# A change to a kernel

A Trainium2 kernel in raw Bass. Each change is traced through the code before it is run; then its result is given, and at the end why.

## The inputs

From the reference program:

~~~python
kernel_name = 'mk_adj_ffn_d2_adj_r2_7bce83'
~~~

The reference program's inputs, by name, type and shape:

~~~text
x: float32 [128, 64, 256]
adj: float32 [128, 64, 64]
nodemask: float32 [128, 64]
L0_gnn_Wqk: float32 [256, 512]
L0_gnn_Wv: float32 [256, 256]
L0_ffn_wg: float32 [256, 8]
L0_ffn_bg: float32 [8]
L0_ffn_w1: float32 [8, 256, 512]
L0_ffn_w3: float32 [8, 256, 512]
L0_ffn_w2: float32 [8, 512, 256]
L1_gnn_W1: float32 [256, 256]
L1_gnn_b1: float32 [256]
L1_gnn_W2: float32 [256, 256]
L1_gnn_b2: float32 [256]
L1_gnn_W3: float32 [256, 256]
L1_gnn_b3: float32 [256]
L1_ffn_Wg: float32 [256, 16]
L1_ffn_bg: float32 [16]
L1_ffn_We: float32 [16, 256, 256]
L1_ffn_be: float32 [16, 256]
~~~

## The kernel

This version passes the check below. Parts that the changes do not touch are left out, as marked.

~~~python
from contextlib import ExitStack
import concourse.bass as bass
from concourse import mybir
from concourse.bass import IndirectOffsetOnAxis, ds
F32 = mybir.dt.float32
F32R = mybir.dt.float32r
I32 = mybir.dt.int32
U32 = mybir.dt.uint32
ALU = mybir.AluOpType
ACT = mybir.ActivationFunctionType
AX = mybir.AxisListType
P = 128
GRAPHS, NODES, D = 128, 64, 256
# ... lines 14 to 16 left out
GROUPS = TILES // GT
KD = D // P
E0, F0 = 8, 512
# ... lines 20 to 49 left out
class At:
    def __init__(self, h, parity, shift=0):
        self.n = 2 * h + parity + shift
        self.slot = (parity + shift) % 2
        self.used = h + (parity + shift) // 2
def straight(first, last, body):
    for k in range(first, last):
        body(k // 2, k % 2)
def looped(eng, first, last, body):
    with eng.Fori(first // 2, last // 2, 1) as h:
        body(h, 0)
        body(h, 1)
def program(nc, x, adjT, maskT, wqkT, wv, wg0, bg0, w1, w3, w2, gw, gb, wg1, bg1, we, be, const, out):
    ctx = ExitStack()
    with ctx:
        def sb(name, shape, dt=F32):
            return ctx.enter_context(nc.sbuf_tensor(name, shape, dt))
        def sem(name):
            return ctx.enter_context(nc.semaphore(name))
# ... lines 69 to 91 left out
        zero = sb("zero", [P, D])
# ... lines 93 to 155 left out
        logit = sb("logit", [P, TILES, E0])
        r_a = sb("r_a", [P, HT, E0])
        r_b = sb("r_b", [P, HT, E0])
        r_c = sb("r_c", [P, HT, E0])
        r_p = sb("r_p", [P, HT, E0])
        pick = sb("pick", [P, 2, HT, E0])
        both = sb("both", [P, HT, E0])
        top = sb("top", [P, 2, HT])
        r_k = sb("r_k", [P, HT])
        weight = sb("weight", [P, TILES, 2])
        slot_f = sb("slot_f", [P, HT])
        slot_i = sb("slot_i", [P, TILES, 2], I32)
        n_f = sb("n_f", [P, E0])
        n_i = sb("n_i", [P, E0], I32)
        n_end = sb("n_end", [P, E0])
        n_base = sb("n_base", [P, E0])
        tile_e = sb("tile_e", [1, max(PART_ITEMS), E0])
        tile_ef = sb("tile_ef", [1, max(PART_ITEMS)])
        pad_f = sb("pad_f", [P, E0])
        pad_ok = sb("pad_ok", [P, E0])
        pad_i = sb("pad_i", [P, 2, E0], I32)
        load_of = sb("load_of", [1, ITEMS], I32)
        used_at = sb("used_at", [1, LOADS], I32)
        n_used = sb("n_used", [1, E0])
        xg = sb("xg", [P, 2, GT, D])
        hrelu, n3 = xg[:, 0], xg[:, 1]
        slot_now = sb("slot_now", [P, 2, GT * 2], I32)
        m_T = sb("m_T", [P, KD, GT, 2])
        lg = sb("lg", [2 * GT, E1])
        lg_e = sb("lg_e", [2 * GT, E1])
        lg_k = sb("lg_k", [2 * GT, E1])
        lg_s = sb("lg_s", [2 * GT, 4])
        spread = sb("spread", [2 * GT, 2, GT])
        gate = sb("gate", [P, 2, GT])
        expert = sb("expert", [P, 2, GT], I32)
        bank = [ctx.enter_context(nc.psum_tensor(f"bank{i}", [P, 512], F32)) for i in range(8)]
        consts_in = sem("consts_in")
        early_in = sem("early_in")
        padded = sem("padded")
        x_copied = sem("x_copied")
        rank_read = sem("rank_read")
        wqk_in = sem("wqk_in")
        zeroed = sem("zeroed")
        mp_mm = sem("mp_mm")
        mp_ready = sem("mp_ready")
        raw_in = [sem(f"raw_in{w}") for w in range(3)]
        hi_in = [sem(f"hi_in{w}") for w in range(3)]
        lo_done = sem("lo_done")
        w_ready = sem("w_ready")
        rows_zeroed = sem("rows_zeroed")
        xin_in = [sem(f"xin_in{s}") for s in range(2)]
        adj_in = [sem(f"adj_in{s}") for s in range(2)]
        x1_out = [sem(f"x1_out{s}") for s in range(2)]
        n1_out = [sem(f"n1_out{s}") for s in range(2)]
        st1_done = sem("st1_done")
        pow1_done, pow2_done, pow3_done, pow4_done = (sem(f"pow{i}_done") for i in range(1, 5))
        mv1_done = sem("mv1_done")
        ve1_done = sem("ve1_done")
        rstd1_done = sem("rstd1_done")
        xn_done = sem("xn_done")
        st2_done = sem("st2_done")
        mv2_done = sem("mv2_done")
        ve2_done = sem("ve2_done")
        rstd2_done = sem("rstd2_done")
        n1_done = sem("n1_done")
        adj_masked = sem("adj_masked")
        tt_mm = sem("tt_mm")
        tt_ready = sem("tt_ready")
        uv_mm = sem("uv_mm")
        v_ready = sem("v_ready")
        w_dot = sem("w_dot")
        w_masked_done = sem("w_masked_done")
        w_row = sem("w_row")
        w_max_done = sem("w_max_done")
        w_sub_done = sem("w_sub_done")
        w_exp_done = sem("w_exp_done")
        w_sum_done = sem("w_sum_done")
# ... lines 233 to 308 left out
        SCATTER_FROM = 12
        SCATTER_TILES = ((0,), (1, 2), (3,))
        ROUTE_STEPS = (8, 9, 10, 11)
        X2_AT = FI + 41
        GATE_STEPS, EXP_AFTER = 10, 3
        blk = ctx.enter_context(nc.Block())
        def tokens4(t, g):
            return t[ds(g * (GT * P), GT * P), :].rearrange("(j p) n -> p j n", p=P)
        @blk.sync
        def _(sp):
            def load(dst, src, done):
                sp.dma_start(dst, src).then_inc(done, 16)
            def by_k(w):
                return w.rearrange("(k p) n -> p k n", p=P)
            load(wqk_stage, wqkT.rearrange("(h k p) n -> p h k n", h=2, p=P), wqk_in)
            load(xin[:, 0], tokens4(x, 0), xin_in[0])
            load(cst[:, :], const, early_in)
            load(mask[:, :], maskT, early_in)
            load(wv_sb[:, :, :], by_k(wv), early_in)
            sp.wait_ge(zeroed, 2)
            def load_adj(g, sems, free_sem, free_at):
                wait(sp, free_sem, free_at)
                for b in range(2):
                    rows = slice(b * NODES, (b + 1) * NODES)
                    sp.dma_start(adj_sb[rows, g.slot, :, rows],
                                 adjT[ds(g.n * (GT * 2), GT * 2), :, :]
                                 .rearrange("(j b) p n -> b p j n", b=2)[b]).then_inc(sems[g.slot], 16)
            def load_x(g):
                wait(sp, x_copied, g.n - 1)
                sp.sem_inc(sp_held, 1)
                wait(sp, xn_done, GT * (g.n - 1))
                sp.dma_start(xin[:, g.slot], tokens4(x, g.n)).then_inc(xin_in[g.slot], 16)
            def store_x1(g):
                sp.wait_ge(x1_done, g.n + 1)
                sp.dma_start(tokens4(x1_dram, g.n), x1[:, g.slot]).then_inc(x1_out[g.slot], 16)
# ... lines 344 to 359 stand in the diff
            for dst, src in (
                (wg0_sb[:, :, :], by_k(wg0)), (bg0_sb[:, :], bg0.partition_broadcast(P)),
                (gw_sb[:, 0], by_k(gw[0])), (gw_sb[:, 1], by_k(gw[1])), (gw_sb[:, 2], by_k(gw[2])),
                (gb_sb[:, 0], gb[0].partition_broadcast(P)), (gb_sb[:, 1], gb[1].partition_broadcast(P)),
                (gb_sb[:, 2], gb[2].partition_broadcast(P)),
                (wg1_sb[:, :, :], by_k(wg1)), (bg1_sb[:, :], bg1.partition_broadcast(2 * GT)),
            ):
                load(dst, src, consts_in)
# ... lines 368 to 378 stand in the diff
                             ).then_inc(xs_in[i.slot], 16)
            def store_rows(i, part):
                sp.wait_ge(y_ready, i.n + 1)
                sp.dma_start(ys_dram[part][ds((i.n - part * FI) * P, P), :], y_sb[:, i.slot]
                             ).then_inc(ys_out[i.slot], 16)
            def stage_f(load_part, store_part):
                def body(h, par):
                    load_rows(At(h, par), load_part)
                    store_rows(At(h, par, -4), store_part)
                return body
            def part_scattered(groups, part):
                for s in range(2):
                    sp.wait_ge(scattered[s], (groups // 2) * GT * 2 * 16)
                sp.wait_ge(padded, (part + 1) * E0 * 16)
            for s in range(2):
                sp.wait_ge(x1_out[s], 16 * GROUPS // 2)
                sp.wait_ge(n1_out[s], 16 * GROUPS // 2)
            sp.wait_ge(n1T_mm, 2 * GROUPS)
            def load_c(g):
                wait(sp, x3_done, g.n - 1)
                sp.dma_start(x2[:, g.slot], tokens4(x1_dram, g.n)).then_inc(x2_in[g.slot], 16)
            def load_adj_c(g):
                load_adj(g, adjc_in, a_mm[2], 2 * (g.n - 1))
            part_scattered(FG, 0)
            straight(0, 4, lambda h, par: load_rows(At(h, par), 0))
            straight(4, 6, stage_f(0, 0))
            looped(sp, 6, FI - 1, stage_f(0, 0))
            straight(FI - 1, FI, stage_f(0, 0))
            part_scattered(GROUPS, 1)
            straight(FI, FI + 4, stage_f(1, 0))
            straight(FI + 4, FI + 5, stage_f(1, 1))
            for par in range(2):
                load_c(At(0, par))
                load_adj_c(At(0, par))
            def load_we(h, par):
                e = 2 * h + par - (FI + 5)
                sp.dma_start(we_sb[:, ds(e * (KD * D), KD * D)].rearrange("p (k n) -> p k n", k=KD),
                             we[ds(e, 1), :, :].rearrange("e (k p) n -> p (e k) n", p=P)).then_inc(we_in, 16)
            def stage_f_we(h, par):
                stage_f(1, 1)(h, par)
                load_we(h, par)
            looped(sp, FI + 5, FI + 5 + E1, stage_f_we)
            looped(sp, FI + 5 + E1, ITEMS, stage_f(1, 1))
            straight(ITEMS, ITEMS + 4, lambda h, par: store_rows(At(h, par, -4), 1))
            def store_out(g):
                sp.wait_ge(out_done, g.n + 1)
                sp.dma_start(tokens4(out, g.n), outc).then_inc(out_out, 16)
            def stage_c(nxt2, nxt, prev):
                def body(h, par):
                    if nxt:
                        load_adj_c(At(h, par, 1))
                    if nxt2:
                        load_c(At(h, par, 2))
                    if prev:
# ... lines 433 to 436 left out
            looped(sp, 4, GROUPS - 2, stage_c(True, True, True))
            straight(GROUPS - 2, GROUPS - 1, stage_c(False, True, True))
            straight(GROUPS - 1, GROUPS + 1, stage_c(False, False, True))
            sp.wait_ge(out_out, 16 * GROUPS)
            for s in range(2):
                sp.wait_ge(n1_out[s], 16 * GROUPS // 2)
                sp.wait_ge(ys_out[s], 16 * ITEMS // 2)
        @blk.gpsimd
        def _(pool):
            pool.memset(adj_sb, 0.0).then_inc(zeroed, 1)
            pool.memset(zero[:, :], 0.0).then_inc(zeroed, 1)
# ... lines 448 to 476 left out
                        pool.indirect_dma_start(xs_dram[part], IndirectOffsetOnAxis(ap=at, axis=0),
                                                xg[:, q.slot, j], None).then_inc(scattered[q.slot], 16)
            def matrix(w, e):
                src = (w1, w3, w2)[w]
                return src[ds(e, 1), :, :].rearrange("e (k p) n -> p (e k) n", p=P)
            def as_rows(part, w):
                return part.rearrange("p (k n) -> p k n", n=(F0, F0, D)[w])
            def load_raw(e):
                for w in range(3):
                    pool.dma_start(as_rows(w_raw[w], w), matrix(w, e)).then_inc(raw_in[w], 16)
            def in_ring(t, w, slot):
                at = slot * WEIGHTS + w * KD * F0
                return t[:, at:at + KD * F0]
            def load_hi(e, slot):
                for w in range(3):
                    pool.dma_start(as_rows(in_ring(w_hi, w, slot), w), matrix(w, e)).then_inc(hi_in[w], 16)
            def split(q, slot, w):
                pool.wait_ge(raw_in[w], 16 * (q + 1))
                pool.wait_ge(hi_in[w], 16 * (q + 1))
                pool.sem_inc(pool_held, 1)
                pool.tensor_tensor(in_ring(w_lo, w, slot), w_raw[w], in_ring(w_hi, w, slot).bitcast(F32),
                                   ALU.subtract).then_inc(lo_done, 1)
                if w == 2:
                    pool.wait_ge(lo_done, 3 * (q + 1))
                    pool.sem_inc(w_ready, 1)
            def prepare(q, e, slot, more=True):
                used = pool.value_load(used_at[0:1, ds(q - 2, 1)], min_val=1, max_val=ITEMS + 1)
                pool.wait_ge(y_mm, used)
                pool.sem_inc(pool_held, 1)
                load_hi(e, slot)
                for w in range(3):
                    split(q, slot, w)
                if more:
                    load_raw(e + 1 if isinstance(e, int) and e < E0 - 1 else 0 if isinstance(e, int) else e + 1)
            def pad(part):
                for e in range(E0):
                    at = pad_i[:, part, e:e + 1].bitcast(U32)
                    pool.indirect_dma_start(xs_dram[part], IndirectOffsetOnAxis(ap=at, axis=0),
                                            zero[:, :], None).then_inc(padded, 16)
            def stage_a(nxt, prev, scat):
                def body(h, par):
                    if scat:
                        q = At(h - SCATTER_FROM // 2, par)
                        load_for_scatter(At(h - SCATTER_FROM // 2, par, 1)) if scat == 1 else None
                        scatter(q, 0, 0)
                    if nxt:
                        rsqrt(At(h, par, 1), mv1, mv1_done, ve1, ve1_done, rstd1, pow1_done, shift1, rstd1_done)
                    if scat:
                        scatter(q, 1, 0)
                    if prev:
                        rsqrt(At(h, par, -1), mv2, mv2_done, ve2, ve2_done, rstd2, pow2_done, shift2, rstd2_done)
                    if scat:
                        scatter(q, 2, 0)
                return body
            straight(-1, 0, stage_a(True, False, 0))
            straight(0, 1, stage_a(True, False, 0))
            for e in range(2):
                load_raw(e)
                load_hi(e, e)
                for w in range(3):
                    straight(1 + 3 * e + w, 2 + 3 * e + w, stage_a(True, True, 0))
                    split(e, e, w)
            load_raw(2)
            straight(7, 8, stage_a(True, True, 0))
            looped(pool, 8, SCATTER_FROM, stage_a(True, True, 0))
# ... lines 542 to 552 stand in the diff
            def second(more):
                def body(h, par):
                    if more:
                        load_for_scatter(At(h, par, 1))
                    for turn in range(3):
                        scatter(At(h, par), turn, 1)
                return body
            for q in range(2, 2 + (GROUPS - FG) // 2):
                g = FG + 2 * (q - 2)
                straight(g, g + 1, second(True))
                straight(g + 1, g + 2, second(g + 2 < GROUPS))
                prepare(q, q, q % 2)
            for q in range(2 + (GROUPS - FG) // 2, E0):
                prepare(q, q, q % 2)
            for q in (E0, E0 + 1):
                prepare(q, q - E0, q % 2)
            def gather_y(g, part):
                wait(pool, x2_done, g.n - 1)
                pool.wait_ge(slots_copied, GROUPS + g.n)
                pool.sem_inc(pool_held, 1)
                copy_slots(g)
                pool.wait_ge(slots_copied, GROUPS + g.n + 1)
                pool.sem_inc(pool_held, 1)
                for j in range(GT):
                    for c in range(2):
                        at = slot_now[:, g.slot, 2 * j + c:2 * j + c + 1].bitcast(U32)
                        pool.indirect_dma_start(yg[:, g.slot, j, c], None, ys_dram[part],
                                                IndirectOffsetOnAxis(ap=at, axis=0)).then_inc(yg_in[g.slot], 16)
            def gather_be(g):
                pool.wait_ge(expert_ready, g.n + 1)
                wait(pool, out_done, g.n)
                pool.sem_inc(pool_held, 1)
                for j in range(GT):
                    pool.indirect_dma_start(beg[:, j], None, be,
                                            IndirectOffsetOnAxis(ap=expert[:, g.slot, j:j + 1].bitcast(U32),
# ... lines 588 to 590 left out
            def stage_c(nxt2, nxt, cur, prev, part=0):
                def body(h, par):
                    if nxt2:
                        gather_y(At(h, par, 2), part)
                    if prev:
                        gather_be(At(h, par, -1))
                    if nxt:
                        norm2(At(h, par, 1))
                    if cur:
# ... lines 600 to 620 left out
            looped(pool, FG - 2, GROUPS - 2, stage_c(True, True, True, True, 1))
# ... lines 622 to 625 left out
        def _(act):
# ... lines 627 to 636 left out
            def copy_tt(g, j):
                t = g.n * GT + j
                act.wait_ge(tt_mm, t + 1)
                wait(act, uv_mm, t + 1 - GT)
                act.activation(tt[:, j].rearrange("p a k n -> p (a k n)"), bank[0][:, :], ACT.Copy
                               ).then_inc(tt_ready, 1)
# ... lines 643 to 652 left out
                act.activation(x1[:, g.slot].rearrange("p j n -> p (j n)"),
                               xin[:, g.slot].rearrange("p j n -> p (j n)"), ACT.Copy).then_inc(x_copied, 1)
            def norm_rows(dst, src, rstd, shift):
                return [act.activation(dst[:, j], src[:, j], ACT.Identity, scale=rstd[:, j:j + 1],
                                       bias=shift[:, j:j + 1]) for j in range(GT)]
            def norm_x(g):
                act.wait_ge(rstd1_done, g.n + 1)
                wait(act, tt_mm, GT * (g.n - 1))
                wait(act, w_dot, GT * (g.n - 1))
                for ins in norm_rows(xn[:, g.slot], xin[:, g.slot], rstd1, shift1):
                    ins.then_inc(xn_done, 1)
            def norm_x1(g):
                act.wait_ge(rstd2_done, g.n + 1)
                wait(act, n1_out[g.slot], 16 * g.used)
                wait(act, n1T_mm, 2 * (g.n - 1))
                norm_rows(n1[:, g.slot], x1[:, g.slot], rstd2, shift2)[-1].then_inc(n1_done, 1)
            def exp_w(g):
                act.wait_ge(w_sub_done, g.n + 1)
                act.activation(w_exp[:, :, :], w_sub[:, :, :], ACT.Exp).then_inc(w_exp_done, 1)
            def copy_n1T(g, pair):
                act.wait_ge(n1T_mm, 2 * g.n + pair + 1)
                wait(act, logit_mm, g.n)
                act.activation(n1T[:, 2 * pair:2 * pair + 2].rearrange("p j k n -> p (j k n)"),
                               bank[1][:, :], ACT.Copy).then_inc(n1T_ready, 1)
            def copy_logit(g):
                act.wait_ge(logit_mm, g.n + 1)
                act.sem_inc(act_held, 1)
                act.activation(logit[:, ds(g.n * GT, GT), :].rearrange("p j e -> p (j e)"),
                               bank[7][:, 0:GT * E0], ACT.Copy).then_inc(logit_ready, 1)
            def route_exps(part, k):
                act.wait_ge(route_exp, 6 * part + 2 * k + 1)
                act.activation(r_b[:, 0:PART_T[part], :], r_a[:, 0:PART_T[part], :], ACT.Exp
                               ).then_inc(route_exp, 1)
            def stage_a(nxt, cur, prev, last, route=None):
                def body(h, par):
# ... lines 688 to 705 stand in the diff
                    if cur:
                        copy_v(g, 2)
                        copy_x(g)
                    if route is not None:
                        route_exps(0, route)
                    if cur:
                        copy_v(g, 3)
                    if nxt:
# ... lines 714 to 721 stand in the diff
            copy_tt(At(0, 0), 0)
            straight(0, 1, stage_a(True, True, False, False))
            straight(1, 2, stage_a(True, True, True, False))
            straight(2, 4, stage_a(True, True, True, True))
            looped(act, 4, ROUTE_STEPS[0], stage_a(True, True, True, True))
            for k in range(3):
                straight(ROUTE_STEPS[k], ROUTE_STEPS[k] + 1, stage_a(True, True, True, True, k))
            straight(ROUTE_STEPS[3], ROUTE_STEPS[3] + 1, stage_a(True, True, True, True))
            straight(ROUTE_STEPS[3] + 1, GROUPS - 1, stage_a(True, True, True, True))
            straight(GROUPS - 1, GROUPS, stage_a(False, True, True, True))
            straight(GROUPS, GROUPS + 1, stage_a(False, False, True, True))
            straight(GROUPS + 1, GROUPS + 2, stage_a(False, False, False, True))
            for k in range(3):
                route_exps(1, k)
            for s in range(2):
                act.wait_ge(x1_out[s], 16 * GROUPS // 2)
                act.wait_ge(n1_out[s], 16 * GROUPS // 2)
            def gelu(i):
                act.wait_ge(w1_mm, i.n + 1)
                wait(act, h_done, i.n - 1)
                act.activation(g_sb[:, i.slot], bank[2 + i.slot][:, :], ACT.Gelu).then_inc(gelu_done, 1)
            def hi_h(i):
                act.wait_ge(hsT_mm, i.n + 1)
                wait(act, y_mm, i.n)
                act.activation(hsT_hi[:, i.slot], bank[0][:, :], ACT.Copy).then_inc(hsT_hi_ready, 1)
            def hi_x(i):
                act.wait_ge(xsT_mm, i.n + 1)
                wait(act, w3_mm, i.n - 1)
                act.activation(xsT_hi[:, i.slot], bank[1][:, 0:D], ACT.Copy).then_inc(xsT_hi_ready, 1)
            def stage_f(first, second, third):
                def body(h, par):
                    if third:
                        hi_h(At(h, par, -2))
                    if first:
                        hi_x(At(h, par))
# ... lines 757 to 762 left out
            looped(act, 4, ITEMS, stage_f(True, True, True))
            straight(ITEMS, ITEMS + 1, stage_f(False, True, True))
            straight(ITEMS + 1, ITEMS + 2, stage_f(False, False, True))
            def norm_x2(g):
                act.wait_ge(rstd3_done, g.n + 1)
                wait(act, a_mm[0], 2 * (g.n - 1))
                norm_rows(n2[:, g.slot], x2[:, g.slot], rstd1, shift1)[-1].then_inc(n2_done, 1)
            def norm_x3(g):
                act.wait_ge(rstd4_done, g.n + 1)
                wait(act, n3T_mm, 2 * g.n)
                norm_rows(n3, x3[:, g.slot], rstd2, shift2)[-1].then_inc(n3_done, 1)
            norm_x2(At(0, 0))
            for s in range(2):
                act.wait_ge(scattered[s], 2 * GT * 16 * GROUPS // 2)
            def copy_a(g, layer, pair):
                act.wait_ge(a_mm[layer], 2 * g.n + pair + 1)
                act.activation(hT[:, 2 * pair:2 * pair + 2].rearrange("p j k n -> p (j k n)"),
                               bank[pair][:, :], ACT.Copy).then_inc(a_ready[layer], 1)
            def relu(g, layer, pair):
                act.wait_ge(b_added[layer], 2 * g.n + pair + 1)
                act.activation(hrelu[:, 2 * pair:2 * pair + 2], hsum[:, 2 * pair:2 * pair + 2],
                               ACT.Relu).then_inc(relu_done[layer], 1)
            def copy_n3T(g, pair):
                act.wait_ge(n3T_mm, 2 * g.n + pair + 1)
                wait(act, out_mm, 2 * (g.n - 1) + pair + 1)
                wait(act, m_done, g.n)
                for b in range(2):
                    ins = act.activation(
                        n3z[:, 2 * pair:2 * pair + 2, :, b, b * NODES:(b + 1) * NODES],
                        bank[4 + pair].rearrange("p (j k n) -> p j k n", j=2, k=KD)
                        [:, :, :, b * NODES:(b + 1) * NODES], ACT.Copy)
                ins.then_inc(n3z_ready, 1)
            def exp_lg(g):
                act.wait_ge(gate_step, GATE_STEPS * g.n + EXP_AFTER)
                act.activation(lg_e[:, :], lg_k[:, :], ACT.Exp, accum_out=lg_s[:, 2:3]).then_inc(lg_exp, 1)
            def stage_c(nxt, cur, prev):
                def body(h, par):
                    g, gp = At(h, par), At(h, par, -1)
# ... lines 801 to 806 stand in the diff
                    if cur:
                        relu(g, 0, 1)
                    if prev:
                        copy_n3T(gp, 1)
                    if cur:
                        copy_a(g, 1, 0)
                        copy_a(g, 1, 1)
                        relu(g, 1, 0)
                        relu(g, 1, 1)
                    if prev:
                        exp_lg(gp)
                    if cur:
                        copy_a(g, 2, 0)
# ... lines 820 to 827 stand in the diff
            straight(1, 4, stage_c(True, True, True))
            looped(act, 4, GROUPS - 2, stage_c(True, True, True))
            straight(GROUPS - 2, GROUPS - 1, stage_c(True, True, True))
            straight(GROUPS - 1, GROUPS, stage_c(False, True, True))
            straight(GROUPS, GROUPS + 1, stage_c(False, False, True))
        @blk.tensor
        def _(pe):
            pe.wait_ge(wqk_in, 16)
            pe.wait_ge(early_in, 16 * EARLY)
            for b in range(KD):
                for k in range(KD):
                    mm = pe.matmul(bank[b][:, 0:D], wqk_stage[:, 1, k, b * P:(b + 1) * P],
                                   wqk_stage[:, 0, k, :], start=(k == 0), stop=(k == KD - 1))
                mm.then_inc(mp_mm, 1)
            pe.wait_ge(mp_ready, 2)
            def adj_and_transposes(g, j):
                t = g.n * GT + j
                pe.wait_ge(adj_masked, t + 1)
                pe.wait_ge(xn_done, t + 1)
                wait(pe, tt_ready, t)
                for k in range(KD):
                    pe.matmul(bank[0][:, k * P:(k + 1) * P], xn[:, g.slot, j, k * P:(k + 1) * P],
                              adj_sb[:, g.slot, j], start=True, stop=True)
                for k in range(KD):
                    mm = pe.transpose(bank[0][:, D + k * P:D + (k + 1) * P],
                                      xn[:, g.slot, j, k * P:(k + 1) * P], ident)
                mm.then_inc(tt_mm, 1)
            def u_and_v(g, j):
                t = g.n * GT + j
                pe.wait_ge(tt_ready, t + 1)
                wait(pe, w_dot, t - 1)
                wait(pe, v_ready, t - 1)
                for k in range(KD):
                    pe.matmul(bank[2 + j % 2][:, 0:D], tt[:, j, 0, k], mp[:, k], start=(k == 0), stop=(k == KD - 1))
                for k in range(KD):
# ... lines 863 to 870 left out
                pe.wait_ge(w_prob_done, g.n + 1)
                pe.matmul(bank[6][:, P:P + GT], w_prob[:, :, :].rearrange("j g n -> j (g n)"),
                          ident[0:GT, 0:GT], start=True, stop=True).then_inc(p_mm, 1)
            def n1_transposes(g, pair):
                pe.wait_ge(n1_done, g.n + 1)
                wait(pe, n1T_ready, 2 * g.n + pair)
                for j in range(2):
                    for k in range(KD):
                        mm = pe.transpose(bank[1][:, (j * KD + k) * P:(j * KD + k + 1) * P],
                                          n1[:, g.slot, 2 * pair + j, k * P:(k + 1) * P], ident)
                mm.then_inc(n1T_mm, 1)
            def logits(g):
                pe.wait_ge(n1T_ready, 2 * g.n + 2)
                wait(pe, logit_ready, g.n)
                for j in range(GT):
                    for k in range(KD):
                        mm = pe.matmul(bank[7][:, j * E0:(j + 1) * E0], n1T[:, j, k], wg0_sb[:, k],
                                       start=(k == 0), stop=(k == KD - 1))
                mm.then_inc(logit_mm, 1)
            def route_counts(part):
                pe.wait_ge(both_ready, part + 1)
                wait(pe, logit_ready, (ROUTE_STEPS[3] - 2, GROUPS)[part])
                n = PART_T[part] * E0
                a = both[:, 0:PART_T[part], :].rearrange("p t e -> p (t e)")
                pe.matmul(bank[7][:, 0:n], const_of("ones"), a, start=True, stop=True).then_inc(counts_mm, 1)
            def route_ranks(part):
                pe.wait_ge(counts_read, part + 1)
                n = PART_T[part] * E0
                a = both[:, 0:PART_T[part], :].rearrange("p t e -> p (t e)")
                pe.matmul(bank[7][:, 0:n], const_of("before"), a, start=True, stop=True).then_inc(ranks_mm, 1)
            def stage_a(nxt, cur, prev, last, route=False):
                def body(h, par):
                    g1, g, gp, gl = (At(h, par, d) for d in (1, 0, -1, -2))
                    if cur:
                        adj_and_transposes(g, 1)
# ... lines 906 to 924 stand in the diff
                        route_ranks(0)
                    if nxt:
                        adj_and_transposes(g1, 0)
                    if route:
                        pe.wait_ge(rank_read, 1)
                    if last:
                        logits(gl)
                return body
            adj_and_transposes(At(0, 0), 0)
            straight(0, 1, stage_a(True, True, False, False))
            straight(1, 2, stage_a(True, True, True, False))
            pe.wait_ge(consts_in, 16 * CONSTS)
            straight(2, 4, stage_a(True, True, True, True))
            looped(pe, 4, ROUTE_STEPS[3] - 1, stage_a(True, True, True, True))
            straight(ROUTE_STEPS[3] - 1, ROUTE_STEPS[3], stage_a(True, True, True, True))
            straight(ROUTE_STEPS[3], ROUTE_STEPS[3] + 1, stage_a(True, True, True, True, True))
            straight(ROUTE_STEPS[3] + 1, GROUPS - 1, stage_a(True, True, True, True))
            straight(GROUPS - 1, GROUPS, stage_a(False, True, True, True))
            straight(GROUPS, GROUPS + 1, stage_a(False, False, True, True))
            straight(GROUPS + 1, GROUPS + 2, stage_a(False, False, False, True))
            route_counts(1)
            route_ranks(1)
            pe.wait_ge(routed, 2)
            pe.sem_inc(y_mm, 1)
            def rows_transposes(i):
                pe.wait_ge(xs_in[i.slot], 16 * (i.used + 1))
                wait(pe, xsT_ready, i.n)
                for k in range(KD):
                    mm = pe.transpose(bank[1][:, k * P:(k + 1) * P], xs[:, i.slot, k * P:(k + 1) * P], ident)
                mm.then_inc(xsT_mm, 1)
            def three_passes(to, hi, lo, w_columns, depth):
                n = to.shape[1]
                for a, w in ((hi, w_hi), (hi, w_lo), (lo, w_hi)):
                    for k in range(depth):
                        mm = pe.matmul(to, a[:, k * P:(k + 1) * P], w[:, ds(w_columns + k * n, n)],
# ... lines 960 to 1001 left out
            looped(pe, 4, ITEMS, stage_f(True, True, True))
# ... lines 1003 to 1066 left out
            def stage_c(cur, prev):
                def body(h, par):
                    g, gp = At(h, par), At(h, par, -1)
                    if cur:
                        times_adj(g, 0)
                        times_w(g, 0)
                    if prev:
                        n3_transposes(gp)
                    if cur:
                        times_adj(g, 1)
                        times_w(g, 1)
                    if prev:
                        graph_logits(gp)
                    if cur:
                        times_adj(g, 2)
                        times_w(g, 2, (0,))
                    if prev:
                        spread_gate(gp)
                    if cur:
                        times_w(g, 2, (1,))
                    if prev:
                        graph_expert(gp, 0)
                        graph_expert(gp, 1)
# ... lines 1090 to 1094 left out
            looped(pe, 4, GROUPS, stage_c(True, True))
            straight(GROUPS, GROUPS + 1, stage_c(False, True))
        @blk.vector
        def _(dve):
# ... lines 1099 to 1161 left out
            class Route:
# ... lines 1163 to 1238 left out
                def places(self):
# ... lines 1240 to 1259 left out
                    dve.tensor_tensor(used_at[:, self.part * E0:(self.part + 1) * E0], n_used[:, :],
                                      const_of(f"last{self.part}", 1), ALU.max).then_inc(routed, 1)
# ... lines 1262 to 1264 left out
            def stage_a(nxt, cur, prev, route=None):
                def body(h, par):
                    g1, g, gp = (At(h, par, d) for d in (1, 0, -1))
                    if prev:
                        mask_w(gp)
                    if nxt:
                        stats_x(g1)
                    if prev:
                        sub_max(gp)
                    if cur:
                        dot_w(g, 0)
                    if prev:
                        prob(gp)
                    if cur:
                        dot_w(g, 1)
                    if prev:
                        add_x1(gp)
                    if cur:
                        dot_w(g, 2)
                    if route is not None:
                        route0.piece(route)
                    if prev:
                        stats_x1(gp)
                    if cur:
                        dot_w(g, 3)
                    if route == 3:
                        route0.piece(4)
                return body
# ... lines 1293 to 1295 left out
            looped(dve, 4, ROUTE_STEPS[0], stage_a(True, True, True))
# ... lines 1297 to 1353 left out
            looped(dve, 8, X2_AT, stage_f(True, True, True))
            add_x2(At(0, 0), 0)
            add_x2(At(0, 0), 1)
            looped(dve, X2_AT, X2_AT + 2, stage_f(True, True, True))
            stats_x2(At(0, 0))
            looped(dve, X2_AT + 2, ITEMS, stage_f(True, True, True))
# ... lines 1360 to 1431 left out
            def stage_c(nxt, cur, prev):
                def body(h, par):
                    g1, g, gp = (At(h, par, d) for d in (1, 0, -1))
                    if cur:
                        add_bias(g, 0)
                    if nxt:
                        add_x2(g1, 0)
                    if prev:
                        graph_sum(gp)
                    if cur:
                        add_bias(g, 1)
                    if prev:
                        graph_gate(gp)
                    if nxt:
                        add_x2(g1, 1)
                    if prev:
                        take_gate(gp)
                    elif nxt:
                        stats_x2(g1)
                    if cur:
                        add_bias(g, 2)
                    if nxt and prev:
                        stats_x2(g1)
                    if cur:
                        add_x3(g)
                        stats_x3(g)
                    if prev:
                        finish(gp)
# ... lines 1460 to 1466 left out
            looped(dve, 4, GROUPS - 2, stage_c(True, True, True))
# ... lines 1468 to 1470 left out
def shape_constants():
# ... lines 1472 to 1484 left out
    for part in range(2):
        put(f"restart{part}", np.arange(E0 * PART_T[part]) % PART_T[part] != 0)
        put(f"last{part}", (np.arange(E0) == E0 - 1) * (1 + sum(PART_ITEMS[0:part + 1])))
# ... lines 1488 to 1526 left out
~~~

## The check

Each version is built for the chip and then run in the instruction-level simulator with its race detector on. The run must end, and the outputs must be finite and agree with the reference within bounds. A version can fail by a data race, a semaphore race, a deadlock, NaN or inf, wrong values, a read of memory that it has not written, or a refusal by the build. The simulator fills memory that was never written with NaN and refuses most reads of bytes that still belong to an earlier tile.

## Change 1, to the kernel above

~~~diff
--- before.py
+++ after.py
@@ -344,16 +344,17 @@
             def store_n1(g):
                 sp.wait_ge(n1_done, g.n + 1)
                 sp.dma_start(tokens4(n1_dram, g.n), n1[:, g.slot]).then_inc(n1_out[g.slot], 16)
-            def stage_a(nxt2, nxt, prev):
+            def stage_a(nxt2, nxt, prev, last):
                 def body(h, par):
-                    g1, g0 = At(h, par, 1), At(h, par, -1)
                     if nxt:
+                        g1 = At(h, par, 1)
                         load_adj(g1, adj_in, tt_mm, GT * (g1.n - 1))
+                    if last:
+                        store_n1(At(h, par, -2))
                     if nxt2:
                         load_x(At(h, par, 2))
                     if prev:
-                        store_x1(g0)
-                        store_n1(g0)
+                        store_x1(At(h, par, -1))
                 return body
             load_adj(At(0, 0), adj_in, tt_mm, 0)
             load_x(At(0, 1))
@@ -368,11 +369,12 @@
             for part, end in enumerate(PART_ITEMS):
                 sp.dma_start(xs_dram[part][(end - MOST_PAD) * P:end * P, :].rearrange("(i p) n -> p i n", p=P),
                              zero[:, :].unsqueeze(1).to_broadcast([P, MOST_PAD, D])).then_inc(rows_zeroed, 16)
-            straight(0, 1, stage_a(True, True, False))
-            straight(1, 2, stage_a(True, True, True))
-            looped(sp, 2, GROUPS - 2, stage_a(True, True, True))
-            straight(GROUPS - 2, GROUPS - 1, stage_a(False, True, True))
-            straight(GROUPS - 1, GROUPS + 1, stage_a(False, False, True))
+            straight(0, 1, stage_a(True, True, False, False))
+            straight(1, 2, stage_a(True, True, True, False))
+            looped(sp, 2, GROUPS - 2, stage_a(True, True, True, True))
+            straight(GROUPS - 2, GROUPS - 1, stage_a(False, True, True, True))
+            straight(GROUPS - 1, GROUPS + 1, stage_a(False, False, True, True))
+            straight(GROUPS + 1, GROUPS + 2, stage_a(False, False, False, True))
             def load_rows(i, part):
                 wait(sp, xsT_mm, i.n - 1)
                 sp.dma_start(xs[:, i.slot], xs_dram[part][ds((i.n - part * FI) * P, P), :]
@@ -542,11 +544,11 @@
             pool.wait_ge(routed, 1)
             pool.wait_ge(rows_zeroed, 2 * 16)
             load_for_scatter(At(0, 0))
-            pad(0)
             straight(SCATTER_FROM, GROUPS - 1, stage_a(True, True, 1))
             straight(GROUPS - 1, GROUPS + 1, stage_a(False, True, 1))
             straight(GROUPS + 1, SCATTER_FROM + FG - 1, stage_a(False, False, 1))
             straight(SCATTER_FROM + FG - 1, SCATTER_FROM + FG, stage_a(False, False, 2))
+            pad(0)
             pool.wait_ge(routed, 2)
             load_for_scatter(At(FG // 2, 0))
             pad(1)
@@ -688,18 +690,21 @@
                     g1, g, gp, gl = (At(h, par, d) for d in (1, 0, -1, -2))
                     if cur:
                         copy_tt(g, 1)
+                    if last:
+                        norm_x1(gl)
+                    if cur:
                         copy_v(g, 0)
-                    if last:
-                        copy_n1T(gl, 0)
                     if prev:
                         exp_w(gp)
                     if cur:
                         copy_tt(g, 2)
                         copy_v(g, 1)
                     if last:
+                        copy_n1T(gl, 0)
+                    if cur:
+                        copy_tt(g, 3)
+                    if last:
                         copy_n1T(gl, 1)
-                    if cur:
-                        copy_tt(g, 3)
                     if nxt:
                         norm_x(g1)
                         mask_adj(g1)
@@ -714,8 +719,6 @@
                         copy_tt(g1, 0)
                     if last:
                         copy_logit(gl)
-                    if prev:
-                        norm_x1(gp)
                 return body
             mask_adj(At(0, 0))
             norm_x(At(0, 0))
@@ -801,6 +804,9 @@
                     if cur:
                         copy_a(g, 0, 0)
                         copy_a(g, 0, 1)
+                    if prev:
+                        norm_x3(gp)
+                    if cur:
                         relu(g, 0, 0)
                     if prev:
                         copy_n3T(gp, 0)
@@ -820,8 +826,6 @@
                         copy_a(g, 2, 1)
                     if nxt:
                         norm_x2(At(h, par, 1))
-                    if cur:
-                        norm_x3(g)
                 return body
             act.wait_ge(n3z_zeroed, 1)
             straight(0, 1, stage_c(True, True, False))
@@ -906,19 +910,20 @@
                         u_and_v(g, 0)
                     if prev:
                         w_to_rows(gp)
-                    if last:
-                        n1_transposes(gl, 0)
                     if cur:
                         adj_and_transposes(g, 2)
                         u_and_v(g, 1)
                     if route:
                         route_counts(0)
+                    if last:
+                        n1_transposes(gl, 0)
+                    if cur:
+                        adj_and_transposes(g, 3)
                     if prev:
                         p_to_columns(gp)
                     if last:
                         n1_transposes(gl, 1)
                     if cur:
-                        adj_and_transposes(g, 3)
                         u_and_v(g, 2)
                         u_and_v(g, 3)
                     if route:
~~~

### Trace

**Step 1. The hunks in diff order.**
- Sync `stage_a`: gains `last`. `store_n1` moves from group n-1 to n-2 and ahead of `load_x`; `store_x1` stays at n-1 (n1, x1, `n1_out`, `x1_out`).
- Sync driver: adds trip `GROUPS + 1`.
- Pool: `pad(0)` moves from before the scatter stages to after them (`xs_dram[0]`, `padded`).
- Act `stage_a`: `norm_x1` moves from the end of the stage (gp) to after `copy_tt(g, 1)` of the next stage (gl). `copy_n1T(gl, 0)` moves after `copy_v(g, 1)`, and `copy_n1T(gl, 1)` after `copy_tt(g, 3)` (bank 1, rstd2, shift2, n1, n1T).
- Act `stage_c`: `norm_x3` moves from the end of the stage (g) to after `copy_a(g, 0, 1)` of the next (gp) (n3, rstd2, x3).
- PE `stage_a`: `n1_transposes(gl, 0)` moves after `u_and_v(g, 1)` and `route_counts`; `adj_and_transposes(g, 3)` now precedes `p_to_columns` and `n1_transposes(gl, 1)` (banks 0, 1, 6, 7).

**Step 2. Are all groups still stored and normalised?** GROUPS is 16 (8192 rows, 128 per tile, GT 4). On sync, `last` holds in stages 2 to 17, so `store_n1` covers groups 0 to 15. `prev` holds in stages 1 to 16, so `store_x1` covers 0 to 15. Act's printed trips have `last` in stages 2 to 17, giving `norm_x1` 0 to 15. `At(h, par, -2)` gives n = 2h+par-2, slot par, used h-1. At stage 2, used is 0 and n1 is written freely. At stage 4 group 2 has used 1 and waits for 16, which is `store_n1(0)`. Stage 17 waits for `n1_out[1]` at 16*7, satisfied by group 13. Final totals 16*8 per slot match.

**Step 3. Does sync deadlock in stage g?** The order is `load_adj(g+1)` (tt_mm 4g, from stage g-1), `store_n1(g-2)` (n1_done g-1), `load_x(g+2)` (x_copied g+1, xn_done 4(g+1)), `store_x1(g-1)`. n1_done g-1 comes from Act stage g, second item. That item needs `rstd2_done` for g-2, from Pool stage g-1 after DVE `stats_x1(g-2)` in DVE stage g-1; nothing there needs sync's stage g. The input xin of group g+1, needed by `norm_x(g1)` in Act stage g, was loaded in sync stage g-1. `load_adj(g+1)` stands before the new wait. No cycle on sync.

**Step 4. PE and Act walked together, middle stage g.**
PE: adj1, uv0, w_to_rows, adj2, uv1, n1T0, adj3, p, n1T1, uv2, uv3, adj(g+1,0), logits.
Act: tt1, norm_x1, v0, exp_w, tt2, v1, n1T0 copy, tt3, n1T1 copy, norm_x, mask_adj, v2, copy_x, v3, tt(g+1,0), logit copy.
- adj2 waits `tt_ready` for tt1: first on Act. 
- exp_w needs `sub_max` after w_to_rows, which stands before adj2. 
- n1T0 needs norm_x1, second on Act, and `n1T_ready` 2(g-2), finished last stage. 
- copy_n1T0 stands before tt3; n1T0 stands before adj3, and adj3's `tt_ready` is tt2, ahead of the copy. 
- p waits `w_prob_done`: DVE prob needs exp_w (earlier on Act) and `dot_w(g, 0)` (uv0, earlier on PE). 
- n1T1 needs `n1T_ready` 2(g-2)+1, the copy just made; Act meanwhile does tt3, whose adj3 is already issued. 
- uv2 waits w_dot and v_ready at t-1, dots and copies of tile (g,0); uv3 those of (g,1), with tt3 done. DVE reaches dot 1 after prob.
- `copy_n1T` waits `logit_mm` g-2, the preceding stage's logits.
Every wait points backwards.

**Step 5. Tail and route stages.** Stage 16: Act norm_x1(14), exp_w(15), copies; PE w_to_rows(15), n1T0, p, n1T1. Stage 17 has only the group 15 items. Both run through. In stage 11 `route_counts(0)` now precedes n1T0; it still precedes uv2 as before and waits `both_ready` 1 and `logit_ready` 9. Logits of group 8 are issued in stage 10, so 9 is reachable without n1T of group 9. The producer of `both_ready` is in left-out lines; nothing of n1T(9) can feed it before logits(9), which stands after the rank read.

**Step 6. Can rstd2 be rewritten under the later `norm_x1`?** The later read is the obvious danger: rstd2 and shift2 have no slot, and `rsqrt` takes no consumer semaphore. Pool rewrites them for group n after `mv2` from `stats_x1(n)` in DVE stage n+1. On DVE `prob(n)` precedes it and requires `exp_w(n)`. On Act stage n+1, `norm_x1(gl)` with gl = n-1 stands before `exp_w(gp)`. The Trainium skill states that ScalarE's queue is strict FIFO, so the exponent's completion follows those reads. The chain closes at `exp_w(gp)`.

**Step 7. x1 and n1 bytes.** `norm_x1(g-2)` reads x1 in the same slot that `copy_x(g)` writes, later in the same stage on the same engine. Its store, `store_x1(g-2)`, is in sync stage g-1; `copy_x`'s wait is in a left-out line, but neither side of it moved. n1 is guarded by `n1_out` and `n1T_mm` 2(n-1), both still inside `norm_x1`. Readers of `n1_dram` start at Pool stage 12 with group 0, and their waits are left out; the stores carry the same semaphore and counts.

**Step 8. PSUM.** Bank 1 alternates n1T pair and copy through `n1T_mm`/`n1T_ready`. Bank 0 is held by `tt_ready`. Bank 6's p matmul only moved later; the next w_to_rows follows DVE's masking, itself after `add_x1`. Bank 7 is untouched.

**Step 9. `pad(0)` late.** It reads `pad_i[:, 0]`, and `pad_i` has a part dimension, so part 1's routing need not overwrite it. Scatter does not need it unless a left-out line waits on `padded`; the visible waits are `part_scattered`'s. Sync waits for 128 before loading rows, and `pad(0)` is issued before any `prepare`, whose `y_mm` waits depend on those rows. No hang.

Could `pad(1)` fill the 128? The two pads are now close, separated by `routed` 2 and one scatter load, with no printed wait for `padded` on Pool. The Trainium skill warns that DMAs in flight on one semaphore can fill a count early. Earlier, the scatters and any waits on them lay between the pads; those waits are in left-out lines. Both pads use the same Pool queue with increments in issue order, and neither version prints an explicit wait for `pad(0)`. By the skill's warning the hazard stays open on paper; this is the least certain place.

**Step 10. `stage_c`.** `norm_x3(gp)` runs in stages 1 to 16, groups 0 to 15. In stage g it follows `copy_a(g, 0, *)`, which needs `times_adj(g, 0)`, first on PE; `n3_transposes(gp)` comes after `times_w(g, 0)`, so PE waits for something Act can reach. `rstd4_done` comes from DVE's `stats_x3(g-1)`, at the end of DVE stage g-1, ahead of `finish`. The wait `n3T_mm` 2(g-1) is met by stage g-1's transposes. rstd2 for g is rewritten after `stats_x3(g)`, which needs `add_bias(g, 2)`, hence `copy_a(g, 2)`, later on Act than `norm_x3(gp)`. x3 has two slots, the next writer of that slot being `add_x3(g+1)`, a stage later. `norm_x2` uses rstd1, so the new place of `norm_x3` touches nothing of it.

**Step 11. Weighing.** No cycle, lost group or unguarded buffer appears in the printed lines. The riskiest new access is the later read of rstd2 in `norm_x1(gl)`, closed by its place ahead of `exp_w(gp)`. What remains is the shared `padded` count, a possible semaphore race. The forecast is a pass.

Verdict before the run: it passes the check (chance of passing: 80 in 100).

### Result

The version failed with a semaphore race.

~~~text
SemaphoreRace: Pool (I-1101) increments semaphore 102:padded from 128 to 144 and is not ordered after SP (I-211)'s wait for it >= 128, which can be met by Pool (I-1072) (incremented it to 16), Pool (I-1075) (incremented it to 32), Pool (I-1078) (incremented it to 48), Pool (I-1081) (incremented it to 64), Pool (I-1084) (incremented it to 80), Pool (I-1087) (incremented it to 96), Pool (I-1090) (incremented it to 112), Pool (I-1093) (incremented it to 128) and also by Pool (I-1075) (incremented it to 32), Pool (I-1078) (incremented it to 48), Pool (I-1081) (incremented it to 64), Pool (I-1084) (incremented it to 80), Pool (I-1087) (incremented it to 96), Pool (I-1090) (incremented it to 112), Pool (I-1093) (incremented it to 128) and this update: on hardware the wait may pass after either.
~~~

## Trying a fix

Step 9 found it: SP's wait for `padded` >= 128 counts the eight increments of `pad(0)`, and the increment from 128 to 144 is the first of `pad(1)`, ordered after neither. Pool must wait for the full 128 immediately before `pad(1)`; `pad(0)` may stay late.

~~~diff
--- before.py
+++ after.py
@@ -552,4 +552,5 @@
             pool.wait_ge(routed, 2)
             load_for_scatter(At(FG // 2, 0))
+            pool.wait_ge(padded, E0 * 16)
             pad(1)
             def second(more):
~~~

All eight increments of `pad(0)` must land before Pool issues `pad(1)`, so the increment to 144 is ordered after everything that SP's 128 counts. The new wait cannot hang: `pad(0)` is already issued, and its DMAs need nothing that Pool issues later. The count is 8 * 16 = 128. What is left is a second fault in the moved norms or stores that the race hid; their chains closed in the trace, so a pass is likely. Chance of passing: 87 in 100.

The patched version passed the check.

The run confirms that a wait for 128 between the pads orders the second batch; the patched version was not run on a chip. The patch cures the fault, keeps `pad(0)` late and gives up the overlap of the two pads. "Pool must wait for the full 128 immediately before `pad(1)`" is too narrow: any place after `pad(0)` and before `pad(1)` would do.

## Why change 1 failed

By the Trainium skill's DMA page, engines finish independently, so two DMAs in flight on one semaphore can fill a wait early. Before the change, the `FG` scatter stages stood between the pads; likely their unprinted waits on `scattered` ordered `pad(0)` first. A chip's wait could pass while `xs_dram[0]` rows are unpadded; whether an output would change is not run.

The trace in hindsight. Step 9 found the place, cited the right warning and left it open, but weakened the suspicion with "Both pads use the same Pool queue with increments in issue order". That was assumed: each of the 16 DMA engines posts its own +1, so a fast engine can post for `pad(1)` while a slow one still owes `pad(0)`. Issue order on a queue is not arrival order. The step also noted that the scatter stages and any waits in them had lain between the pads, but did not count their loss against the change.

The printed code sufficed to doubt a pass: one `padded` for both parts, a wait of 128 that is half the final 256, and no printed Pool line tying `pad(1)` to the landing of `pad(0)` or to SP's wait (the body of `load_for_scatter` is left out). Step 11 then called this what remains and forecast a pass. The patched version supplies the missing tie with one wait. The recounts in steps 2 and 5 hold.

To carry over. When a change moves a batch of DMAs next to another batch that increments the same semaphore, check that an intermediate wait cannot be filled by the second batch: something must hold the second until the first has fully landed or until the wait itself has passed, or each needs its own semaphore.
